# Deeper second-pass buffering with an early and a late prefetch, and finer hand-offs in the window preparation and the batch-norm statistics

A Trainium2 kernel in raw Bass, reviewed for correctness before it was run.

## The reference

~~~python
import numpy as np
import jax
import jax.numpy as jnp
def _softmax(x, axis=-1):
    return jax.nn.softmax(x, axis=axis)
def _gelu(x):
    return jax.nn.gelu(x, approximate=True)
def _silu(x):
    return jax.nn.silu(x)
def _sigmoid(x):
    return jax.nn.sigmoid(x)
def _layernorm(x, axis=-1, eps=1e-05):
    m = jnp.mean(x, axis=axis, keepdims=True)
    v = jnp.var(x, axis=axis, keepdims=True)
    return (x - m) / jnp.sqrt(v + eps)
def _scatter_add(tgt, idx, src, axis=0):
    return tgt.at[idx].add(src)
def _segment_sum(src, seg, n):
    return jax.ops.segment_sum(src, seg, n)
kernel_name = 'mk_gnn_resnorm_d1_gnn_r32_ecaa13'
def setup_inputs(seed: int=0):
    np.random.seed(seed)
    _w = jnp.asarray
    def _rec_inputs():
        import jax
        import jax.numpy as jnp
        _gk = jax.random.key(seed)
        x = -7.329e-05 + 0.9999 * jax.random.normal(jax.random.fold_in(_gk, 1), (50000, 512), jnp.float32)
        _s = jax.random.randint(jax.random.fold_in(_gk, 2), (12500,), 0, 50000, jnp.int32)
        _d = jax.random.randint(jax.random.fold_in(_gk, 3), (12500,), 0, 50000, jnp.int32)
        _loop = jnp.arange(50000, dtype=jnp.int32)
        src = jnp.concatenate([_s, _d, _loop])
        dst = jnp.concatenate([_d, _s, _loop])
        _o = jnp.argsort(dst, stable=True)
        src = src[_o]
        dst = dst[_o]
        return (x, src, dst)
    x, src, dst = _rec_inputs()
    def _L0_gnn_setup():
        import jax, jax.numpy as jnp
        import numpy as np
        N = 3125
        E = 25000
        D_IN = 512
        D_OUT = 512
        EPS = 1e-05
        key = jax.random.key(seed)
        k = jax.random.split(key, 7)
        x = jax.random.normal(k[0], (N, D_IN), dtype=jnp.float32)
        edge_index = jax.random.randint(k[1], (2, E), 0, N, dtype=jnp.int64)
        W_l = jax.random.normal(k[2], (D_OUT, D_IN), dtype=jnp.float32) * 0.02
        b_l = jnp.zeros((D_OUT,), dtype=jnp.float32)
        W_r = jax.random.normal(k[3], (D_OUT, D_IN), dtype=jnp.float32) * 0.02
        gamma = jnp.ones((D_OUT,), dtype=jnp.float32)
        beta = jnp.zeros((D_OUT,), dtype=jnp.float32)
        return {'x': x, 'edge_index': edge_index, 'W_l': W_l, 'b_l': b_l, 'W_r': W_r, 'gamma': gamma, 'beta': beta}
    _L0_gnn_all = _L0_gnn_setup()
    _L0_gnn_in = {k: v for k, v in _L0_gnn_all.items() if k in ('W_l', 'b_l', 'W_r', 'gamma', 'beta')}
    del _L0_gnn_all
    return {'x': x, 'src': src, 'dst': dst, 'L0_gnn_W_l': _L0_gnn_in['W_l'], 'L0_gnn_b_l': _L0_gnn_in['b_l'], 'L0_gnn_W_r': _L0_gnn_in['W_r'], 'L0_gnn_gamma': _L0_gnn_in['gamma'], 'L0_gnn_beta': _L0_gnn_in['beta']}
def reference(x, src, dst, L0_gnn_W_l, L0_gnn_b_l, L0_gnn_W_r, L0_gnn_gamma, L0_gnn_beta):
    import jax
    import jax.numpy as jnp
    def _L0_gnn_ref(x, edge_index, W_l, b_l, W_r, gamma, beta):
        import jax, jax.numpy as jnp
        import numpy as np
        N = 3125
        E = 25000
        D_IN = 512
        D_OUT = 512
        EPS = 1e-05
        n = x.shape[0]
        src, dst = (edge_index[0], edge_index[1])
        summed = jax.ops.segment_sum(x[src], dst, num_segments=n)
        cnt = jax.ops.segment_sum(jnp.ones((src.shape[0],), x.dtype), dst, num_segments=n)
        aggr = summed / jnp.maximum(cnt, 1.0)[:, None]
        h = aggr @ W_l.T + b_l + x @ W_r.T
        mu = jnp.mean(h, axis=0)
        var = jnp.mean(jnp.square(h - mu), axis=0)
        h_norm = (h - mu) * jax.lax.rsqrt(var + EPS) * gamma + beta
        return jax.nn.relu(h_norm)
    edge_index = jnp.stack([src, dst])
    x = _layernorm(x + _L0_gnn_ref(x, edge_index, L0_gnn_W_l, L0_gnn_b_l, L0_gnn_W_r, L0_gnn_gamma, L0_gnn_beta), axis=-1)
    return x
_drawn_inputs = setup_inputs
def setup_inputs(seed=0):
    import zlib
    import numpy as np
    out = dict(_drawn_inputs(seed))
    spreads = {'L0_gnn_b_l': (0.0, 0.1), 'L0_gnn_gamma': (1.0, 0.2), 'L0_gnn_beta': (0.0, 0.1)}
    factors = {}
    for name, (base, spread) in spreads.items():
        noise = np.random.default_rng([zlib.crc32(name.encode()), seed]).standard_normal(out[name].shape)
        drawn = base * np.exp(spread * noise) if base else spread * noise
        out[name] = jnp.asarray(drawn.astype(out[name].dtype))
    for name, factor in factors.items():
        out[name] = (out[name] * factor).astype(out[name].dtype)
    return out
~~~

## The kernel before

This version passed the check below.

Parts that the change does not touch are left out, as marked.

~~~python
from contextlib import ExitStack
import concourse.bass as bass
from concourse import mybir
ALU = mybir.AluOpType
ACT = mybir.ActivationFunctionType
AX = mybir.AxisListType
F32 = mybir.dt.float32
F32R = mybir.dt.float32r
BF16 = mybir.dt.bfloat16
I32 = mybir.dt.int32
U32 = mybir.dt.uint32
P = 128
GT = 4
GR = GT * P
WIN = 3
LOOP = 2 * GT
H2 = 4
KEPT = 2
EPS = 1e-5
def largest_divisor(n, most):
    return max(k for k in range(1, most + 1) if n % k == 0)
def kernel_body(
    nc, x, xT_whole, xT_part, src, dst, wT_l, b_l, wT_r, gamma, beta, out
):
    N, D = x.shape
    E = src.shape[0]
    KC = D // P
    TILES = -(-N // P)
    GROUPS = -(-TILES // GT)
    LAST_ROWS = N - (TILES - 1) * P
    EB = largest_divisor(E, P)
    NB = E // EB
    BP = largest_divisor(NB, P)
    BC = NB // BP
    PAIRS = (GROUPS - 1) // 2
    ROUNDS2 = (GROUPS - 1) // H2
    REST = LOOP * PAIRS
    EMPTY = 1 << 16
    assert D == KC * P and KC == GT and N < EMPTY and TILES <= 512
    assert WIN * EB >= P
    assert GROUPS % KEPT == 0 and GROUPS > 2 * H2 and N - (GROUPS - 1) * GR >= 2 * P
    assert REST + 7 >= TILES and REST + LOOP >= GROUPS * GT - GT + 1 and PAIRS >= 1
    def rows_of(i):
        return LAST_ROWS if isinstance(i, int) and i == TILES - 1 else P
    def chunk_exists(i):
        return not isinstance(i, int) or i < GROUPS * GT
    def x_chunks(base, c):
        first = c - c % GT + GT
# ... lines 49 to 61 left out
    CW = D + 8
    sum_dram = nc.dram_tensor("sum_scratch", (N, CW), F32).ap()
    mean_dram = nc.dram_tensor("mean_scratch", (N, D), F32).ap()
    h_dram = nc.dram_tensor("h_scratch", (GROUPS, P, KC, GR), F32).ap()
    def x_group(g):
        return x[bass.ds(g * GR, GR), :].rearrange("(t p) f -> p t f", p=P)
    with ExitStack() as ctx:
        def sem(name):
            return ctx.enter_context(nc.semaphore(name))
        def allocator(stack, side="left"):
            return lambda name, shape, dt: stack.enter_context(nc.sbuf_tensor(name, shape, dt, side=side))
        sb = allocator(ctx)
        def ps(name, shape, dt=F32):
            return ctx.enter_context(nc.psum_tensor(name, shape, dt))
# ... lines 76 to 132 left out
        both = allocator(ctx, "right")
        xs = both("xs", [P, 2, GT, D], F32)
        h_out = both("h_out", [P, 2, KC, GR], F32)
        hot_slot = s1("hot_slot", [P, 2, WIN, P], BF16)
        hot_dst = s1("hot_dst", [P, 2, WIN, P], BF16)
        ct = s1("ct", [P, 4, 8], F32)
        idx_u = s1("idx_u", [P, 4, 1], U32)
        spread = s1("spread", [P, 4, P], F32R)
        rows = s1("rows", [P, 2, D], F32)
        rows_hi = s1("rows_hi", [P, 2, D], F32R)
        rows_lo = s1("rows_lo", [P, 2, D], F32R)
        x_self = s1("x_self", [P, 2, D], F32)
        aggr = s1("aggr", [P, 2, D], F32)
        aT_hi = s1("aT_hi", [P, 2, KC, GR], F32R)
        aT_lo = s1("aT_lo", [P, 2, KC, GR], F32R)
        one.close()
        two = ExitStack()
        s2 = allocator(two)
        x_more = s2("x_more", [P, H2 - KEPT, GT, D], F32)
        h_more = s2("h_more", [P, H2 - KEPT, KC, GR], F32)
        r2 = s2("r2", [P, 2, KC, GR], F32)
        o2 = s2("o2", [P, 2, GT, D], F32)
        st2 = s2("st2", [P, 2, GT, 6], F32)
        mv2 = s2("mv2", [P, 2, GT, 2], F32)
        sd2 = s2("sd2", [P, 2, GT, 1], F32)
        rs2 = s2("rs2", [P, 2, GT, 1], F32)
        nm2 = s2("nm2", [P, 2, GT, 1], F32)
        two.close()
        x2 = [xs[:, b] for b in range(KEPT)] + [x_more[:, b] for b in range(H2 - KEPT)]
        h2 = [h_out[:, b] for b in range(KEPT)] + [h_more[:, b] for b in range(H2 - KEPT)]
        ph = [ps(f"ph{i}", [P, GR]) for i in range(4)]
        paT = [ps(f"paT{i}", [P, KC * P]) for i in range(2)]
        pagg = ps("pagg", [P, D])
        pslot = ps("pslot", [P, 512])
        pwin = [*paT, pagg, pslot]
        s_w = [sem(f"w{m}_loaded") for m in "lr"]
        s_ends = sem("ends_loaded")
        s_vec = sem("vec_loaded")
        s_const = sem("constants_ready")
        s_p0 = sem("prep_vector")
        s_pool0 = sem("pool_step")
        s_wa = sem("windows_copied")
        s_wh = sem("w_hi")
        s_wl = sem("w_lo")
        s_first = sem("first_blocks")
        s_win = sem("windows_picked")
        s_wu = sem("windows_read")
        s_rank = sem("ranks_summed")
        s_pv = sem("prep_vector_step")
# ... lines 182 to 246 left out
        def _(sp):
            def load_xT(g, b):
                if isinstance(g, int) and (g + 1) * GR > N:
                    sp.dma_start(xT_raw[:, b, :, 0:N - g * GR], xT_part).then_inc(s_xt[b], 16)
                else:
                    sp.dma_start(xT_raw[:, b], xT_whole[g]).then_inc(s_xt[b], 16)
            sp.dma_start(ends[:, 0], src.rearrange("(c b p) -> b c p", b=BP, p=EB)).then_inc(s_ends, 16)
            sp.dma_start(ends[:, 1], dst.rearrange("(c b p) -> b c p", b=BP, p=EB)).then_inc(s_ends, 16)
            for m, w in ((1, wT_r), (0, wT_l)):
                sp.dma_start(w_raw[:, m], w.rearrange("(c p) f -> p c f", p=P)).then_inc(s_w[m], 16)
# ... lines 257 to 261 left out
            def load_x(g, b):
                if isinstance(g, int) and (g + 1) * GR > N:
# ... lines 264 to 266 left out
                    lot.then_inc(s_x[b], 16)
                    sp.dma_start(xs[0:LAST_ROWS, b, full], x[N - LAST_ROWS:N, :]).then_inc(s_xp, 16)
                else:
                    sp.dma_start(xs[:, b], x_group(g)).then_inc(s_x[b], 16)
            sp.wait_ge(s_wl, 2 * KC)
            load_x(0, 0)
            load_x(1, 1)
            sp.wait_ge(s_flag, 1)
            with sp.If(sp.value_load(left_over[0:1, 0:1], min_val=0, max_val=E) > 0):
# ... lines 276 to 281 left out
                with sp.Fori(0, NB) as n:
# ... lines 283 to 287 left out
                    sp.dma_start(e_row[0:EB, 0:EB], dst.bitcast(U32)[bass.ds(n * EB, EB)]
                                 .rearrange("(o p) -> o p", o=1).to_broadcast([EB, EB])).then_inc(s_sl, 16)
                sp.wait_ge(s_blk, NB + 1)
                def mean_tile(d, n):
# ... lines 292 to 302 left out
            def group(g, b, after):
# ... lines 304 to 310 left out
                sp.wait_ge(s_hc, GT * g + 4 + GT)
                sp.dma_start(h_dram[g], h_out[:, b]).then_inc(s_st[b], 16)
                sp.wait_ge(s_st[b], 8 * (g - b) + 16)
                sp.sem_inc(s_stfree, 1)
            if PAIRS > 1:
                with sp.Fori(0, PAIRS - 1) as q:
                    for b in range(2):
                        group(2 * q + b, b, True)
            for g in range(2 * PAIRS - 2, GROUPS):
                group(g, g % 2, g + 2 < GROUPS)
            def load2(k, b):
                g = group_of(k)
                sp.dma_start(h2[b], h_dram[g]).then_inc(s_h2[b], 16)
                sp.dma_start(x2[b], x_group(g)).then_inc(s_x2[b], 16)
            def store2(k, b):
                g = group_of(k)
                sp.wait_ge(s_oa, 2 * k + 2)
                sp.wait_ge(s_od, 2 * k + 2)
                if cols_of(k) < GR:
                    full = cols_of(k) // P
                    sp.dma_start(out[g * GR:g * GR + full * P, :].rearrange("(t p) f -> p t f", p=P),
                                 o2[:, b, 0:full]).then_inc(s_os[b], 16)
                    sp.dma_start(out[N - LAST_ROWS:N, :], o2[0:LAST_ROWS, b, full]).then_inc(s_os[b], 16)
                else:
                    sp.dma_start(out[bass.ds(g * GR, GR), :].rearrange("(t p) f -> p t f", p=P),
                                 o2[:, b]).then_inc(s_os[b], 16)
            sp.wait_ge(s_comp, TILES)
            sp.wait_ge(s_xl, GROUPS * GT)
            for k in range(KEPT, H2):
                load2(k, k)
            for k in range(H2):
                store2(k, k % 2)
                load2(k + H2, k)
            rounds2 = (GROUPS - H2) // H2
            if rounds2 > 1:
                with sp.Fori(1, rounds2) as q:
                    for k in range(H2):
                        store2(H2 * q + k, k % 2)
                        load2(H2 * q + (k + H2), k)
            for k in range(H2 * max(rounds2, 1), GROUPS):
                store2(k, k % 2)
                if k + H2 < GROUPS:
                    load2(k + H2, k % H2)
            for b in range(2):
                sp.wait_ge(s_os[b], out_free(GROUPS + b, b))
        @block.tensor
        def _(pe):
            def product(base, c, m, hi, lo, first):
                b, fc = c // GT % 2, c % GT
                u = base + c
                cols = GR
                if isinstance(base, int):
                    cols = min(GR, N - (u // GT) * GR)
                for kc in range(KC):
                    for part, side in (("hi", hi), ("hi", lo), ("lo", hi)):
                        done = not first and kc == KC - 1 and part == "lo"
                        last = pe.matmul(ph[fc][:, 0:cols], wT[m, part][:, kc, fc * P:(fc + 1) * P],
                                         side[:, b, kc, 0:cols],
                                         start=first and kc == 0 and part == "hi" and side is hi, stop=done)
                return last
            pe.wait_ge(s_const, 2)
            pe.wait_ge(s_p0, 1)
            for c in range(BC):
                last = pe.matmul(pslot[:, 0:TILES], ones_b[0:BP, :], before[:, c, :], start=c == 0, stop=c == BC - 1)
            last.then_inc(s_first, 1)
            for j in range(WIN):
                pe.wait_ge(s_p0, 2 + j)
                if j > 0:
                    pe.wait_ge(s_wu, j)
                for a in range(4):
                    for c in range(BC):
                        last = pe.matmul(pwin[a][0:EB, 0:TILES], part_b[:, a, c, :], pick[:, j, c, :],
                                         start=c == 0, stop=c == BC - 1)
                last.then_inc(s_win, 1)
                if j == 0:
                    pe.wait_ge(s_wl, KC)
                    pe.wait_ge(s_xl, GT)
                product(0, j, "r", xT_hi, xT_lo, True)
            pe.wait_ge(s_p0, 2 + WIN)
            for j in range(WIN):
                last = pe.matmul(pwin[j][0:EB, 0:TILES], tri[0:EB, 0:EB], member[0:EB, j, :], start=True, stop=j == 0)
                for k in range(j):
                    last = pe.matmul(pwin[j][0:EB, 0:TILES], ones_b[0:EB, 0:EB], member[0:EB, k, :], start=False,
                                     stop=k == j - 1)
            last.then_inc(s_rank, 1)
            for j in range(WIN, KC):
                product(0, j, "r", xT_hi, xT_lo, True)
            pe.wait_ge(s_cov, 1)
            pe.matmul(pslot[0:1, 0:1], covered[0:EB, 0:1], ones_f[0:EB, :], start=True, stop=True).then_inc(s_covs, 1)
            pe.wait_ge(s_flag, 1)
            with pe.If(pe.value_load(left_over[0:1, 0:1], min_val=0, max_val=E) > 0):
                with pe.Fori(0, NB) as n:
                    pe.wait_ge(s_eq, 3 * n + 2)
                    pe.wait_ge(s_sg, 16 * n + 16)
                    pe.matmul(pagg[0:EB, :], same[0:EB, 0:EB], e_x[0:EB, 0:D], start=True, stop=True)
                    pe.matmul(pslot[0:EB, 0:CW - D], same[0:EB, 0:EB], e_x[0:EB, D:CW], start=True,
                              stop=True).then_inc(s_sp, 1)
            pe.wait_ge(s_tab, 1)
            def fill_slots(base, c):
# ... lines 410 to 417 left out
                for j in range(WIN):
                    last = pe.matmul(pslot[:, 3:5], hot_dst[0:EB, b, j, :], vals[0:EB, j, i, 3:5],
                                     start=j == 0, stop=j == WIN - 1)
                last.then_inc(s_comp, 1)
            def sum_rows(base, c):
                i = base + c
# ... lines 424 to 430 left out
            def transpose_aggr(base, c):
# ... lines 432 to 436 left out
                for kc in range(KC):
                    last = pe.transpose(paT[c % 2][:, kc * P:kc * P + n], aggr[0:n, c % 2, kc * P:(kc + 1) * P], ident[0:n, 0:n])
                last.then_inc(s_atr, 1)
            def slot(base, c, main):
                if exists(base + c + 7):
# ... lines 442 to 453 left out
                if main:
                    if c == 0 and isinstance(base, int):
                        pe.wait_ge(s_wl, 2 * KC)
                    if c % GT == 0:
                        pe.wait_ge(s_al, min(ready, TILES) if isinstance(ready, int) else ready)
                    product(base, c, "l", aT_hi, aT_lo, False).then_inc(s_main, 1)
            for c in range(-8, LOOP):
                slot(0, c, c >= 0)
# ... lines 462 to 466 left out
            def back(g, b, cols):
                tiles = -(-cols // P)
                for t in range(tiles):
# ... lines 470 to 474 left out
                    for fc in range(KC):
                        last = pe.transpose(ph[t][0:n, fc * P:(fc + 1) * P], r2[:, b, fc, t * P:t * P + n], ident[:])
                    last.then_inc(s_t2, 1 if t < tiles - 1 else GT - tiles + 1)
            for k in range(2):
                back(k, k, cols_of(k))
            with pe.Fori(1, PAIRS) as q:
                for b in range(2):
                    back(2 * q + b, b, GR)
            for k in range(2 * PAIRS, GROUPS):
                back(k, k % 2, GR)
        @block.scalar
        def _(act):
            def w_hi(m):
                act.wait_ge(s_w["lr".index(m)], 16)
                for kc in range(KC):
                    act.activation(wT[m, "hi"][:, kc, :], w_raw[:, "lr".index(m), kc, :], ACT.Copy).then_inc(s_wh, 1)
            def x_hi(base, c):
                i = base + c
                b, kc = c // GT % 2, c % GT
                cols = min(GR, N - (i // GT) * GR) if isinstance(i, int) else GR
                act.wait_ge(s_xt[b], 2 * base + 16 * (c // LOOP) + 16)
                if not (isinstance(i, int) and i < LOOP):
                    act.wait_ge(s_main, GT * (c // GT) + base - GT)
                act.activation(xT_hi[:, b, kc, 0:cols], xT_raw[:, b, kc, 0:cols], ACT.Copy).then_inc(s_xh, 1)
            w_hi("r")
            for c in range(GT):
                x_hi(0, c)
            w_hi("l")
            for j in range(WIN):
                act.wait_ge(s_win, j + 1)
                a = slice(0, EB)
                sh, slo, dh, dlo = (pwin[k][a, 0:TILES] for k in range(4))
                act.activation(tmp[a, 1], dlo, ACT.Copy)
                act.activation(tmp[a, 0], slo, ACT.Copy, bias=1.0)
                act.activation(vals[a, j, 0:TILES, 1], slo, ACT.Copy)
                act.activation(vals[a, j, 0:TILES, 0], sh, ACT.Copy, bias=-256.0).then_inc(s_wa, 1)
            act.sem_inc(s_hc, 4)
            act.sem_inc(s_stfree, 2)
            act.wait_ge(s_tab, 1)
            act.wait_ge(s_vec, 48)
            def self_share(base, c):
                i = base + c
                b, t, n = c // GT % 2, c % GT, rows_of(i)
                act.wait_ge(s_x[b], 2 * base + 16 * (c // LOOP) + 16)
                if n < P:
                    act.wait_ge(s_xp, 16)
                act.wait_ge(s_is, 4 * i + 4)
                if not (isinstance(i, int) and i < 2):
                    act.wait_ge(s_aggr, i - 1)
                act.activation(x_self[0:n, c % 2, :], xs[0:n, b, t, :], ACT.Copy,
                               scale=ct[0:n, c % 4, 7:8]).then_inc(s_xself, 1)
            def hi_of(base, c, bank, ready, side, done):
                i = base + c
                b, t, n = c // GT % 2, c % GT, rows_of(i)
                act.wait_ge(ready, i + 1)
                if not (isinstance(i, int) and i < LOOP):
                    act.wait_ge(s_main, GT * (c // GT) + base - GT)
                part = bank[c % 2][:, 0:KC * P].rearrange("p (c r) -> p c r", c=KC)[:, :, 0:n]
                act.activation(side[:, b, :, t * P:t * P + n], part, ACT.Copy).then_inc(done, 1)
            def rows_high(base, c):
                i = base + c
# ... lines 536 to 539 left out
                if not (isinstance(i, int) and i < 2):
                    act.wait_ge(s_agg, i - 1)
                act.activation(rows_hi[:, c % 2, :], rows[:, c % 2, :], ACT.Copy).then_inc(s_gh, 1)
            def copy_h(base, c):
                u = base + c
                b, fc = c // GT % 2, c % GT
                cols = min(GR, N - (u // GT) * GR) if isinstance(base, int) else GR
                act.wait_ge(s_main, u + 1)
                if fc == 0:
                    g1 = c // GT + (base // GT if isinstance(base, int) else q2[0])
                    act.wait_ge(s_stfree, g1 + 1)
                    act.wait_ge(s_bn, GT * g1 + GT)
                act.activation(h_out[:, b, fc, 0:cols], ph[fc][:, 0:cols], ACT.Identity,
                               bias=vec[:, 0, fc:fc + 1]).then_inc(s_hc, 1)
            q2 = [0]
            def slot(base, c, main):
                if exists(base + c + 5):
                    self_share(base, c + 5)
                for k in x_chunks(base, c):
                    x_hi(base, k)
                if exists(base + c + 4):
                    hi_of(base, c + 4, paT, s_atr, aT_hi, s_ah)
                if exists(base + c + 6):
                    rows_high(base, c + 6)
                if main:
                    copy_h(base, c)
            for c in range(-8, LOOP):
                slot(0, c, c >= 0)
            with act.Fori(1, PAIRS) as q:
                q2[0] = 2 * q
                for c in range(LOOP):
                    slot(LOOP * q, c, True)
            for c in range(GROUPS * GT - REST):
                slot(REST, c, True)
            act.wait_ge(s_bnv, 1)
            act.activation(bn_t[:, 0, :], bn_mv[:, :, 1], ACT.Sqrt, bias=eps_c[:]).then_inc(s_bns, 1)
            act.wait_ge(s_bnr, 1)
            def relu(q, k):
                g, b, cols = H2 * q + k, k % 2, cols_of(H2 * q + k)
                if not isinstance(g, int) or g >= KEPT:
                    act.wait_ge(s_h2[k % H2], loaded(q, k))
                if not isinstance(g, int) or g >= 2:
                    act.wait_ge(s_t2, GT * g - GT)
                for fc in range(KC):
                    act.activation(r2[:, b, fc, 0:cols], h2[k % H2][:, fc, 0:cols], ACT.Relu,
                                   bias=bn_bias[:, fc:fc + 1], scale=bn_scale[:, fc:fc + 1]).then_inc(s_relu, 1)
            def root(g, k):
                b = k % 2
                act.wait_ge(s_m2, GT * g + GT)
                act.activation(sd2[:, b, :, 0], mv2[:, b, :, 1], ACT.Sqrt, bias=eps_c[:]).then_inc(s_sd, 1)
            def normalise(g, k):
                b = k % 2
                act.wait_ge(s_rs, 2 * g + 2)
                if not isinstance(g, int) or g >= 2:
                    act.wait_ge(s_os[b], out_free(g, b))
                for t in range(2):
                    act.activation(o2[:, b, t, :], x2[k % H2][:, t, :], ACT.Identity, bias=nm2[:, b, t, :],
                                   scale=rs2[:, b, t, :]).then_inc(s_oa, 1)
            def step2(q, k):
                g = H2 * q + k
                if not isinstance(g, int) or g + 1 < GROUPS:
                    relu(q, k + 1)
                if not isinstance(g, int) or g > 0:
                    normalise(g - 1, k - 1)
                if not isinstance(g, int) or g < GROUPS:
                    root(g, k)
            relu(0, 0)
            for k in range(H2):
                step2(0, k)
            if ROUNDS2 > 1:
                with act.Fori(1, ROUNDS2) as q:
                    for k in range(H2):
                        step2(q, k)
            for g in range(H2 * max(ROUNDS2, 1), GROUPS + 1):
                step2(g // H2, g % H2)
        @block.vector
        def _(dve):
            steps = {s_pv: 0, s_gv: 0}
            def link(ins, s=s_pv):
                steps[s] += 1
                ins.then_inc(s, 1)
                dve.wait_ge(s, steps[s])
            dve.memset(eps_c[:], EPS)
            dve.memset(vals[:, :, :, 3:4], 1.0)
            dve.memset(ones_f[:], 1.0)
            dve.wait_ge(s_ends, 32)
            dve.wait_ge(s_const, 2)
            dve.tensor_copy(last_f[:], ends[:, 1, :, EB - 1])
            link(dve.tensor_scalar(part_i[:, 0], ends[:, 1], 1, None, ALU.add))
            link(dve.tensor_scalar(part_i[:, 2], part_i[:, 0], 8, None, ALU.logical_shift_right))
            link(dve.tensor_scalar(part_i[:, 3], part_i[:, 0], 255, None, ALU.bitwise_and))
            link(dve.tensor_scalar(part_i[:, 0], ends[:, 0], 8, None, ALU.logical_shift_right))
            link(dve.tensor_scalar(part_i[:, 1], ends[:, 0], 255, None, ALU.bitwise_and))
            link(dve.tensor_copy(part_b[:], part_i[:]))
            for c in range(BC):
                last = dve.tensor_scalar(before[:, c, :], d128[0:BP, :], last_f[:, c:c + 1], None, ALU.is_gt)
            last.then_inc(s_p0, 1)
            dve.wait_ge(s_first, 1)
            link(dve.tensor_copy(first_b[:], pslot[:, 0:TILES]))
            for j in range(WIN):
                for c in range(BC):
                    last = dve.tensor_scalar(pick[:, j, c, :], first_b[0:BP, :], block_id[0:BP, c, j:j + 1], None,
                                             ALU.is_equal)
                last.then_inc(s_p0, 1)
            a = slice(0, EB)
            for j in range(WIN):
                dve.wait_ge(s_wa, j + 1)
                dve.scalar_tensor_tensor(tmp[a, 2], pwin[0][a, 0:TILES], 256.0, tmp[a, 0], ALU.mult, ALU.add)
                dve.scalar_tensor_tensor(tmp[a, 3], pwin[2][a, 0:TILES], 256.0, tmp[a, 1],
                                         ALU.mult, ALU.add).then_inc(s_wu, 1)
                dve.wait_ge(s_wu, j + 1)
                dve.tensor_tensor(vals[a, j, 0:TILES, 4], tmp[a, 2], tmp[a, 3], ALU.is_equal)
                link(dve.tensor_tensor(dl[a, j, 0:TILES], tmp[a, 3], d128_1[a, :], ALU.subtract))
                dve.tensor_scalar(vals[a, j, 0:TILES, 2], dl[a, j, 0:TILES], float(P), None, ALU.subtract)
                link(dve.tensor_scalar(tmp[a, 4], dl[a, j, 0:TILES], 0.0, None, ALU.is_ge))
                link(dve.scalar_tensor_tensor(in_tile[a, j, :], dl[a, j, 0:TILES], float(P), tmp[a, 4],
                                              ALU.is_lt, ALU.mult))
                last = dve.scalar_tensor_tensor(member[a, j, :], vals[a, j, 0:TILES, 4], 0.5, in_tile[a, j, :],
                                                ALU.is_lt, ALU.mult)
            last.then_inc(s_p0, 1)
            dve.tensor_reduce(covered[a, 0:1], in_tile[a], AX.XY, ALU.add)
            dve.wait_ge(s_rank, 1)
            for j in range(WIN):
                last = dve.scalar_tensor_tensor(slot1[a, j, 0:TILES], pwin[j][a, 0:TILES], 1.0, member[a, j, :],
                                                ALU.add, ALU.mult)
            link(last)
            link(dve.tensor_reduce(covered[a, 1:2], slot1[a, :, 0:TILES], AX.XY, ALU.max))
            link(dve.tensor_scalar(covered[a, 1:2], covered[a, 1:2], float(P), None, ALU.is_gt))
            dve.tensor_tensor(covered[a, 0:1], covered[a, 0:1], covered[a, 1:2], ALU.subtract).then_inc(s_cov, 1)
            dve.wait_ge(s_covs, 1)
            link(dve.tensor_scalar(left_f[0:1, :], pslot[0:1, 0:1], -1.0, float(E), ALU.mult, ALU.add))
            dve.tensor_copy(left_over[0:1, :], left_f[0:1, :]).then_inc(s_flag, 1)
            dve.wait_ge(s_flag, 1)
            with dve.If(dve.value_load(left_over[0:1, 0:1], min_val=0, max_val=E) > 0):
                link(dve.memset(e_x[:], 1.0), s_gv)
                dve.memset(e_sum[:], 0.0).then_inc(s_zero, 1)
                with dve.Fori(0, NB) as n:
# ... lines 677 to 679 left out
                    dve.wait_ge(s_eq, 3 * n + 1)
                    dve.tensor_scalar(same[a, 0:EB], e_row_f[a, 0:EB], e_dst_f[a], None, ALU.is_equal).then_inc(s_eq, 1)
                    dve.wait_ge(s_eq, 3 * n + 2)
                    dve.scalar_tensor_tensor(earlier[a, 0:EB], iota_0[a, 0:EB], part_no[a], same[a, 0:EB],
                                             ALU.is_lt, ALU.mult).then_inc(s_eq, 1)
                    dve.wait_ge(s_eq, 3 * n + 3)
                    dve.tensor_reduce(repeated[a], earlier[a, 0:EB], AX.X, ALU.max).then_inc(s_er, 1)
                    dve.wait_ge(s_er, n + 1)
                    dve.scalar_tensor_tensor(e_write[a], repeated[a], float(EMPTY), e_dst_f[a], ALU.mult, ALU.add)
                    dve.wait_ge(s_sp, n + 1)
                    dve.wait_ge(s_ss, 16 * n + 16)
                    dve.tensor_tensor(e_sum[a, 0:D], pagg[a, :], e_sum[a, 0:D], ALU.add)
                    dve.tensor_tensor(e_sum[a, D:CW], pslot[a, 0:CW - D], e_sum[a, D:CW], ALU.add).then_inc(s_sa, 1)
                def mean_tile(d, n):
                    dve.wait_ge(s_ml, 16 * d + 16)
                    dve.tensor_scalar(e_count[0:n], e_sum[0:n, D:D + 1], 1.0, None, ALU.max).then_inc(s_mc, 1)
                    dve.wait_ge(s_mc, 2 * d + 1)
                    dve.reciprocal(e_count[0:n], e_count[0:n]).then_inc(s_mc, 1)
                    dve.wait_ge(s_mc, 2 * d + 2)
                    dve.tensor_scalar(e_x[0:n, 0:D], e_sum[0:n, 0:D], e_count[0:n], None, ALU.mult).then_inc(s_mm, 1)
                with dve.Fori(0, TILES - 1) as d:
                    mean_tile(d, P)
# ... lines 702 to 718 left out
            def one_hots(base, c):
# ... lines 720 to 725 left out
                for j in range(WIN):
                    last = dve.tensor_scalar(hot_dst[a, b, j, :], iota_0[a, :], dl[a, j, bass.ds(i, 1)], None, ALU.is_equal)
                last.then_inc(s_hot, 1)
            def indices(base, c):
                i = base + c
# ... lines 731 to 734 left out
                dve.scalar_tensor_tensor(ct[:, k, 5:6], ct[:, k, 0:1], 256.0, ct[:, k, 1:2], ALU.mult, ALU.add)
                dve.tensor_scalar(ct[:, k, 6:7], ct[:, k, 3:4], 1.0, None, ALU.max).then_inc(s_is, 1)
                dve.wait_ge(s_is, 4 * i + 2)
                dve.tensor_scalar(idx_u[:, k, :], ct[:, k, 5:6], float(EMPTY), None, ALU.add)
                dve.reciprocal(ct[:, k, 6:7], ct[:, k, 6:7]).then_inc(s_is, 1)
                dve.tensor_scalar(spread[:, k, :], iota_m[:], ct[:, k, 2:3], None, ALU.is_equal).then_inc(s_idx, 1)
                dve.wait_ge(s_is, 4 * i + 3)
                dve.tensor_tensor(ct[:, k, 7:8], ct[:, k, 4:5], ct[:, k, 6:7], ALU.mult).then_inc(s_is, 1)
            def mean(base, c):
                i = base + c
# ... lines 745 to 749 left out
                dve.scalar_tensor_tensor(aggr[0:n, c % 2, :], pagg[0:n, :], ct[0:n, c % 4, 6:7], x_self[0:n, c % 2, :],
                                         ALU.mult, ALU.add).then_inc(s_aggr, 1)
            def lo_of(base, c, bank, ready, hi, lo, done):
                i = base + c
# ... lines 754 to 758 left out
            def count_h(base, c):
                u = base + c
                fc = c % GT
                cols = min(GR, N - (u // GT) * GR) if isinstance(base, int) else GR
                g = c // GT + (base // GT if isinstance(base, int) else q2[0])
                dve.wait_ge(s_hc, u + 5)
                dve.bn_stats(stats[:, fc, g, :], h_out[:, c // GT % 2, fc, 0:cols]).then_inc(s_bn, 1)
            q2 = [0]
            def slot(base, c, main):
                if exists(base + c + 7):
                    indices(base, c + 7)
                if exists(base + c + 5):
                    mean(base, c + 5)
                if exists(base + c + 8):
                    one_hots(base, c + 8)
                if exists(base + c + 4):
                    lo_of(base, c + 4, paT, s_ah, aT_hi, aT_lo, s_al)
                if main:
                    count_h(base, c)
            for c in range(-8, 0):
                slot(0, c, False)
            with dve.Fori(0, PAIRS) as q:
                q2[0] = 2 * q
                for c in range(LOOP):
                    slot(LOOP * q, c, True)
            for c in range(GROUPS * GT - REST):
                slot(REST, c, True)
            dve.wait_ge(s_bn, GROUPS * GT + 8)
            dve.wait_ge(s_vec, 48)
            for fc in range(KC):
                last = dve.bn_aggr(bn_mv[:, fc, :], stats[:, fc].rearrange("p g s -> p (g s)"))
            last.then_inc(s_bnv, 1)
            dve.wait_ge(s_bns, 1)
            link(dve.reciprocal(bn_t[:, 1, :], bn_t[:, 0, :]))
            link(dve.tensor_tensor(bn_scale[:], bn_t[:, 1, :], vec[:, 1, :], ALU.mult))
            link(dve.tensor_tensor(bn_t[:, 2, :], bn_mv[:, :, 0], bn_scale[:], ALU.mult))
            dve.tensor_tensor(bn_bias[:], vec[:, 2, :], bn_t[:, 2, :], ALU.subtract).then_inc(s_bnr, 1)
            def sum_y(q, k):
                g, b, cols = H2 * q + k, k % 2, cols_of(H2 * q + k)
                tiles = -(-cols // P)
                x_in = x2[k % H2]
                if not isinstance(g, int) or g >= KEPT:
                    dve.wait_ge(s_x2[k % H2], loaded(q, k))
                for t in range(tiles):
                    n = min(P, cols - t * P)
                    dve.wait_ge(s_t2, GT * g + t + 1)
                    dve.tensor_tensor(x_in[0:n, t, :], ph[t][0:n, :], x_in[0:n, t, :],
                                      ALU.add).then_inc(s_y, 1 if t < tiles - 1 else GT - tiles + 1)
                if not isinstance(g, int) or g >= 2:
                    dve.wait_ge(s_oa, 2 * g - 2)
# ... lines 809 to 815 left out
                for t in range(tiles):
                    n = min(P, cols - t * P)
                    last = dve.bn_aggr(mv2[0:n, b, t, :], st2[0:n, b, t, :])
                    last.then_inc(s_m2, 1 if t < tiles - 1 else GT - tiles + 1)
            def invert(g, k):
                b = k % 2
# ... lines 822 to 824 left out
                dve.scalar_tensor_tensor(nm2[:, b, :, 0], mv2[:, b, :, 0], -1.0, rs2[:, b, :, 0],
                                         ALU.mult, ALU.mult).then_inc(s_rs, 1)
            def normalise(g, k):
                b = k % 2
# ... lines 829 to 832 left out
                for t in range(2, tiles):
                    n = min(P, cols_of(g) - t * P)
                    dve.tensor_scalar(o2[0:n, b, t, :], x2[k % H2][0:n, t, :], mv2[0:n, b, t, 0:1],
                                      rs2[0:n, b, t, :], ALU.subtract, ALU.mult).then_inc(
                                          s_od, 1 if t < tiles - 1 else GT - tiles + 1)
            def step2(q, k):
# ... lines 839 to 847 left out
            for b in range(KEPT):
                dve.wait_ge(s_x[b], 8 * GROUPS)
            dve.wait_ge(s_xp, 16)
            for k in range(H2):
# ... lines 852 to 859 left out
        def _(pool):
# ... lines 861 to 901 left out
            with pool.If(left > 0):
                pool.wait_ge(s_zf, 16 * TILES)
                with pool.Fori(0, NB) as n:
                    pool.wait_ge(s_sl, 48 * n + 48)
                    pool.sem_inc(s_go, 1)
                    indexed(e_x[0:EB, 0:D], x[:, :], N, e_src[0:EB, :]).then_inc(s_sg, 16)
                    indexed(e_sum[0:EB, :], sum_dram[:, :], N, e_dst[0:EB, :]).then_inc(s_ss, 16)
                    pool.wait_ge(s_sa, n + 1)
                    pool.sem_inc(s_go, 1)
                    indexed(e_sum[0:EB, :], sum_dram[:, :], N, e_write[0:EB, :], scatter=True).then_inc(s_sc, 16)
                    pool.wait_ge(s_sc, 16 * n + 16)
                    pool.sem_inc(s_blk, 1)
# ... lines 914 to 947 left out
def kernel(**inputs):
# ... lines 949 to 968 left out
    args = [nc.dram_tensor(name, a.shape, mybir.dt.from_np(a.dtype), kind="ExternalInput").ap()
            for name, a in arrays.items()]
    out = nc.dram_tensor("out", x.shape, F32, kind="ExternalOutput").ap()
# ... lines 972 to 974 left out
~~~

## The change

The second pass goes from four buffered groups to six. Two groups load as soon as the first part of the stage-one memory is free, and two more load once the last main product is done. In the preparation, the scalar and vector engines hand each window over in smaller steps, so that the vector engine starts on the destination half while the scalar engine is still copying the source half. The block-boundary comparison is issued ahead of the byte splitting, and each `bn_aggr` runs as soon as its feature chunk has its last statistics.

~~~diff
--- before.py
+++ after.py
@@ -13,10 +13,11 @@
 GT = 4
 GR = GT * P
 WIN = 3
 LOOP = 2 * GT
-H2 = 4
+H2 = 6
 KEPT = 2
+EARLY = 2
 EPS = 1e-5
 def largest_divisor(n, most):
     return max(k for k in range(1, most + 1) if n % k == 0)
 def kernel_body(
@@ -147,20 +148,22 @@
         aT_lo = s1("aT_lo", [P, 2, KC, GR], F32R)
         one.close()
         two = ExitStack()
         s2 = allocator(two)
-        x_more = s2("x_more", [P, H2 - KEPT, GT, D], F32)
-        h_more = s2("h_more", [P, H2 - KEPT, KC, GR], F32)
+        x_early = s2("x_early", [P, EARLY, GT, D], F32)
+        h_early = s2("h_early", [P, EARLY, KC, GR], F32)
+        x_late = s2("x_late", [P, H2 - KEPT - EARLY, GT, D], F32)
+        h_late = s2("h_late", [P, H2 - KEPT - EARLY, KC, GR], F32)
         r2 = s2("r2", [P, 2, KC, GR], F32)
         o2 = s2("o2", [P, 2, GT, D], F32)
         st2 = s2("st2", [P, 2, GT, 6], F32)
         mv2 = s2("mv2", [P, 2, GT, 2], F32)
         sd2 = s2("sd2", [P, 2, GT, 1], F32)
         rs2 = s2("rs2", [P, 2, GT, 1], F32)
         nm2 = s2("nm2", [P, 2, GT, 1], F32)
         two.close()
-        x2 = [xs[:, b] for b in range(KEPT)] + [x_more[:, b] for b in range(H2 - KEPT)]
-        h2 = [h_out[:, b] for b in range(KEPT)] + [h_more[:, b] for b in range(H2 - KEPT)]
+        x2 = [t[:, b] for t in (xs, x_early, x_late) for b in range(t.shape[1])]
+        h2 = [t[:, b] for t in (h_out, h_early, h_late) for b in range(t.shape[1])]
         ph = [ps(f"ph{i}", [P, GR]) for i in range(4)]
         paT = [ps(f"paT{i}", [P, KC * P]) for i in range(2)]
         pagg = ps("pagg", [P, D])
         pslot = ps("pslot", [P, 512])
@@ -335,9 +338,12 @@
                     sp.dma_start(out[bass.ds(g * GR, GR), :].rearrange("(t p) f -> p t f", p=P),
                                  o2[:, b]).then_inc(s_os[b], 16)
             sp.wait_ge(s_comp, TILES)
             sp.wait_ge(s_xl, GROUPS * GT)
-            for k in range(KEPT, H2):
+            for k in range(KEPT, KEPT + EARLY):
+                load2(k, k)
+            sp.wait_ge(s_main, GROUPS * GT)
+            for k in range(KEPT + EARLY, H2):
                 load2(k, k)
             for k in range(H2):
                 store2(k, k % 2)
                 load2(k + H2, k)
@@ -375,9 +381,10 @@
             last.then_inc(s_first, 1)
             for j in range(WIN):
                 pe.wait_ge(s_p0, 2 + j)
                 if j > 0:
-                    pe.wait_ge(s_wu, j)
+                    pe.wait_ge(s_wu, 2 * j)
+                    pe.wait_ge(s_wa, 3 * j)
                 for a in range(4):
                     for c in range(BC):
                         last = pe.matmul(pwin[a][0:EB, 0:TILES], part_b[:, a, c, :], pick[:, j, c, :],
                                          start=c == 0, stop=c == BC - 1)
@@ -503,12 +510,14 @@
             for j in range(WIN):
                 act.wait_ge(s_win, j + 1)
                 a = slice(0, EB)
                 sh, slo, dh, dlo = (pwin[k][a, 0:TILES] for k in range(4))
-                act.activation(tmp[a, 1], dlo, ACT.Copy)
-                act.activation(tmp[a, 0], slo, ACT.Copy, bias=1.0)
-                act.activation(vals[a, j, 0:TILES, 1], slo, ACT.Copy)
-                act.activation(vals[a, j, 0:TILES, 0], sh, ACT.Copy, bias=-256.0).then_inc(s_wa, 1)
+                if j > 0:
+                    act.wait_ge(s_wu, 2 * j)
+                act.activation(tmp[a, 1], dlo, ACT.Copy).then_inc(s_wa, 1)
+                act.activation(vals[a, j, 0:TILES, 0], sh, ACT.Copy, bias=-256.0)
+                act.activation(tmp[a, 0], slo, ACT.Copy, bias=1.0).then_inc(s_wa, 1)
+                act.activation(vals[a, j, 0:TILES, 1], slo, ACT.Copy).then_inc(s_wa, 1)
             act.sem_inc(s_hc, 4)
             act.sem_inc(s_stfree, 2)
             act.wait_ge(s_tab, 1)
             act.wait_ge(s_vec, 48)
@@ -570,9 +579,9 @@
                 for c in range(LOOP):
                     slot(LOOP * q, c, True)
             for c in range(GROUPS * GT - REST):
                 slot(REST, c, True)
-            act.wait_ge(s_bnv, 1)
+            act.wait_ge(s_bnv, KC)
             act.activation(bn_t[:, 0, :], bn_mv[:, :, 1], ACT.Sqrt, bias=eps_c[:]).then_inc(s_bns, 1)
             act.wait_ge(s_bnr, 1)
             def relu(q, k):
                 g, b, cols = H2 * q + k, k % 2, cols_of(H2 * q + k)
@@ -623,18 +632,18 @@
             dve.memset(vals[:, :, :, 3:4], 1.0)
             dve.memset(ones_f[:], 1.0)
             dve.wait_ge(s_ends, 32)
             dve.wait_ge(s_const, 2)
-            dve.tensor_copy(last_f[:], ends[:, 1, :, EB - 1])
+            link(dve.tensor_copy(last_f[:], ends[:, 1, :, EB - 1]))
+            for c in range(BC):
+                last = dve.tensor_scalar(before[:, c, :], d128[0:BP, :], last_f[:, c:c + 1], None, ALU.is_gt)
+            last.then_inc(s_p0, 1)
             link(dve.tensor_scalar(part_i[:, 0], ends[:, 1], 1, None, ALU.add))
             link(dve.tensor_scalar(part_i[:, 2], part_i[:, 0], 8, None, ALU.logical_shift_right))
             link(dve.tensor_scalar(part_i[:, 3], part_i[:, 0], 255, None, ALU.bitwise_and))
             link(dve.tensor_scalar(part_i[:, 0], ends[:, 0], 8, None, ALU.logical_shift_right))
             link(dve.tensor_scalar(part_i[:, 1], ends[:, 0], 255, None, ALU.bitwise_and))
             link(dve.tensor_copy(part_b[:], part_i[:]))
-            for c in range(BC):
-                last = dve.tensor_scalar(before[:, c, :], d128[0:BP, :], last_f[:, c:c + 1], None, ALU.is_gt)
-            last.then_inc(s_p0, 1)
             dve.wait_ge(s_first, 1)
             link(dve.tensor_copy(first_b[:], pslot[:, 0:TILES]))
             for j in range(WIN):
                 for c in range(BC):
@@ -642,13 +651,15 @@
                                              ALU.is_equal)
                 last.then_inc(s_p0, 1)
             a = slice(0, EB)
             for j in range(WIN):
-                dve.wait_ge(s_wa, j + 1)
-                dve.scalar_tensor_tensor(tmp[a, 2], pwin[0][a, 0:TILES], 256.0, tmp[a, 0], ALU.mult, ALU.add)
+                dve.wait_ge(s_wa, 3 * j + 1)
                 dve.scalar_tensor_tensor(tmp[a, 3], pwin[2][a, 0:TILES], 256.0, tmp[a, 1],
                                          ALU.mult, ALU.add).then_inc(s_wu, 1)
-                dve.wait_ge(s_wu, j + 1)
+                dve.wait_ge(s_wa, 3 * j + 2)
+                dve.scalar_tensor_tensor(tmp[a, 2], pwin[0][a, 0:TILES], 256.0, tmp[a, 0],
+                                         ALU.mult, ALU.add).then_inc(s_wu, 1)
+                dve.wait_ge(s_wu, 2 * j + 2)
                 dve.tensor_tensor(vals[a, j, 0:TILES, 4], tmp[a, 2], tmp[a, 3], ALU.is_equal)
                 link(dve.tensor_tensor(dl[a, j, 0:TILES], tmp[a, 3], d128_1[a, :], ALU.subtract))
                 dve.tensor_scalar(vals[a, j, 0:TILES, 2], dl[a, j, 0:TILES], float(P), None, ALU.subtract)
                 link(dve.tensor_scalar(tmp[a, 4], dl[a, j, 0:TILES], 0.0, None, ALU.is_ge))
@@ -782,13 +793,13 @@
                 for c in range(LOOP):
                     slot(LOOP * q, c, True)
             for c in range(GROUPS * GT - REST):
                 slot(REST, c, True)
-            dve.wait_ge(s_bn, GROUPS * GT + 8)
+                fc = REST + c - (GROUPS - 1) * GT
+                if fc >= 0:
+                    dve.wait_ge(s_bn, (GROUPS - 1) * GT + fc + 1 + 8)
+                    dve.bn_aggr(bn_mv[:, fc, :], stats[:, fc].rearrange("p g s -> p (g s)")).then_inc(s_bnv, 1)
             dve.wait_ge(s_vec, 48)
-            for fc in range(KC):
-                last = dve.bn_aggr(bn_mv[:, fc, :], stats[:, fc].rearrange("p g s -> p (g s)"))
-            last.then_inc(s_bnv, 1)
             dve.wait_ge(s_bns, 1)
             link(dve.reciprocal(bn_t[:, 1, :], bn_t[:, 0, :]))
             link(dve.tensor_tensor(bn_scale[:], bn_t[:, 1, :], vec[:, 1, :], ALU.mult))
             link(dve.tensor_tensor(bn_t[:, 2, :], bn_mv[:, :, 0], bn_scale[:], ALU.mult))
~~~

## The check

The check is the build for the chip, then a run in the instruction-level simulator with its race detector on. The run must end, and the outputs must be finite and agree with the reference within bounds. The ways it can end:

A. it passes
B. a data race: two accesses to the same memory (SBUF, PSUM or DRAM) that nothing orders, a PSUM bank conflict among them
C. a semaphore race: a wait that different increments can meet, or an increment or clear that is not ordered with a wait and can change what the wait sees
D. deadlock or hang: instructions wait on each other for ever, whether the build finds the cycle, the simulator stops, or the run times out
E. NaN or inf turns up in an output or on the way
F. wrong values: finite, but they differ from the reference by more than the check allows
G. a read of memory that was never written or still holds another tile's data, or an access out of bounds
H. the build refuses the kernel: no space, an operand or instruction that the hardware rules do not allow, or a check of the builder such as low-precision accumulation
I. the chip stops the program with an error

## The review, before the run

Sizes: E = 75000, EB = 125, NB = 600, BC = 5, TILES = 391, GROUPS = 98, PAIRS = 48, REST = 384.

**Second pass, H2 = 6.**
- SP: `rounds2` = 92 // 6 = 15. The loop covers q = 1..14 and loads up to k = 95. The tail k = 90..97 loads 96 and 97 into slots 0 and 1.
- ACT: ROUNDS2 = 16, so its tail is g = 96..98.
- H2 is even, so `k % 2` still matches the group's parity. `x2[-1 % 6]` is slot 5, as it should be.
- `loaded` and `out_free` are not shown. They are assumed to be written in terms of H2.

**Overlay.**
- `x_early` and `h_early` take the 32 KiB that `x_more` and `h_more` had, behind the same waits.
- The late pair waits for `s_main` at 392. The count is 8 + 47·8 + 8 = 392, so it is reached exactly. By then PE has finished every stage-one read. The remaining `copy_h` and `count_h` touch `h_out`, `ph`, `vec` and `stats`.
- `r2` and `o2` move up 32 KiB, but they are written only after `s_bnr`.
- Stage two is about 96 KiB. The visible s1 tensors are about 57 KiB, and three xT buffers would add 48 KiB, so space looks safe.
- SP owes the main loop nothing while it waits, so no cycle appears.

**Batch norm.** After tail slot c, `s_bn` reaches 393 + c. The wait asks for 388 + (c − 4) + 1 + 8 = 393 + c. Four increments of `s_bnv` meet `wait_ge(s_bnv, KC)`. Safe.

**Early `before`.** `last_f` is now linked before it is read. `part_b` is linked before the first `pick` increment of `s_p0`, which PE awaits. Safe.

**Window hand-off.** ACT now raises `s_wa` three times per window:
- 3j+1 after `tmp[a, 1]`;
- 3j+2 after `tmp[a, 0]`, which also covers the `sh` read before it;
- 3j+3 after `act.activation(vals[a, j, 0:TILES, 1], slo, ACT.Copy)`.

DVE waits only for 3j+1 and 3j+2. ACT's wait `s_wu >= 2*j` protects `tmp` from the next window. The next window's matmuls are held by `pe.wait_ge(s_wa, 3*j)`, which is 3 at j = 1 and 6 at j = 2. That closes windows 0 and 1.

**Last window: the place that deserves the least trust.** For j = 2 the closing read of `slo` gives the ninth increment. The largest waits are 8 on DVE and 6 on PE, so nothing in the changed code waits for 9. An untouched hidden wait would be sized for the old total of 3.

- `slo` is `pwin[1]`, which is `paT[1]`.
- PE's next writer of that bank is the rank loop at j = 1: `pe.matmul(pwin[j][0:EB, 0:TILES], tri[0:EB, 0:EB], ...)`.
- Its only guard is `pe.wait_ge(s_p0, 2 + WIN)`. DVE raises that after the last `member`, having observed `s_wa` at 8 only.
- The `product` calls in between bring no later ACT signal. The `s_wl` and `s_xl` waits sit at j = 0 and concern earlier work.

So an ACT read and a PE write of the same partitions and columns of `paT[1]` have no order. In the old code the single `s_wa` increment sat on ACT's last copy, and DVE waited for it, so `s_p0` carried the order.

The Trainium skill's "PSUM — Partial Sum Buffer" page says that two engines on one bank and quadrant at once collide, and that the hardware does not arbitrate.

DVE has several operations left after 8, so the copy will probably finish first and the values would come out right. That is timing and not an ordering, and a race detector should report it.

The same ninth operation writes `vals[a, 2, :, 1]`, which `fill_slots` reads later. No visible wait orders that pair either: `s_tab` comes through a chain that never saw 9. The PSUM pair comes first.

A `pe.wait_ge(s_wa, 3 * WIN)` before the rank matmuls would close both.

Chances: A 8%, B 84%, C 2%, D 2%, E 0.5%, F 1%, G 1%, H 1%, I 0.5%.

Forecast: B

## The result

The version failed with a data race.

~~~text
PsumBankConflict: PSUM bank conflict (core 0): PE WRITE(paT1) and the earlier Activation READ(paT1) both use PSUM bank 5, partitions 0-31, and nothing orders them: the earlier instruction is Activation instruction #24 and engine PE is only synchronized with Activation instructions through #23. Two engines may not access one 2048-byte PSUM bank within the same 32-partition quadrant at the same time, reads included and whether or not their bytes overlap (here partitions 0-124 on Activation and 0-124 on PE): the bank is one single-ported RAM per partition and the hardware does not arbitrate. On trn2 the NEFF runs to completion and NRT reports TRAINIUM_NC_ERROR_TYPE_PSUM_COLLISION (NRT_EXEC_COMPLETED_WITH_ERR, code 1004), a colliding read can return corrupted data and a colliding Activation or DVE write is mostly dropped; measured for every pairing of a PE write, an Activation read or write and a DVE read or write in one block, clean across quadrants and across banks. Order the two with a semaphore wait, or put them on different banks. (neuron-cc's scheduler fences such pairs, in a pass concourse does not run; Tile serializes the accesses to each PSUM bank.)
Prior Instruction I-2200 : ACT Activation out=[dt.bfloat16@vals_set+4705:[[7056, 125], [6, 391]]] in=[dt.float32@paT1_set:[[512, 125], [1, 391]], 0, 1, 0] func=ActivationFunctionType.Copy  update:S[windows_copied]++1
Current Instruction I-610 :  PE Matmult out=[dt.float32@paT1_set:[[512, 125], [1, 391]]] in=[dt.bfloat16@member_set+391:[[1173, 125], [1, 391]], dt.bfloat16@tri_set:[[128, 125], [1, 125]]] start_tensor_calc=True stop_tensor_calc=False tile_size=(128, 128) tile_position=(0, 0) 
~~~

## The repair

A later version passed the same check. Against the failing version:

~~~diff
--- before.py
+++ after.py
@@ -388,18 +388,19 @@
                     for c in range(BC):
                         last = pe.matmul(pwin[a][0:EB, 0:TILES], part_b[:, a, c, :], pick[:, j, c, :],
                                          start=c == 0, stop=c == BC - 1)
                 last.then_inc(s_win, 1)
                 if j == 0:
                     pe.wait_ge(s_wl, KC)
                     pe.wait_ge(s_xl, GT)
                 product(0, j, "r", xT_hi, xT_lo, True)
             pe.wait_ge(s_p0, 2 + WIN)
+            pe.wait_ge(s_wa, 3 * WIN)
             for j in range(WIN):
                 last = pe.matmul(pwin[j][0:EB, 0:TILES], tri[0:EB, 0:EB], member[0:EB, j, :], start=True, stop=j == 0)
                 for k in range(j):
                     last = pe.matmul(pwin[j][0:EB, 0:TILES], ones_b[0:EB, 0:EB], member[0:EB, k, :], start=False,
                                      stop=k == j - 1)
             last.then_inc(s_rank, 1)
             for j in range(WIN, KC):
                 product(0, j, "r", xT_hi, xT_lo, True)
             pe.wait_ge(s_cov, 1)
~~~

## Why

The fault is in the window hand-off, at the third and last window.

ACT runs four copies per window, as before, and now raises `s_wa` three times. For j = 2 the order is:
1. `tmp[a, 1]` from `dlo`, which raises `s_wa` to 7.
2. `vals[a, j, 0:TILES, 0]` from `sh`, with no increment.
3. `tmp[a, 0]` from `slo`, which raises it to 8.
4. `act.activation(vals[a, j, 0:TILES, 1], slo, ACT.Copy).then_inc(s_wa, 1)`, which raises it to 9.

`slo` is `pwin[1]`, and `pwin = [*paT, pagg, pslot]`, so copy 4 reads `paT1`.

DVE waits for `3 * j + 1` = 7 and `3 * j + 2` = 8, and for nothing higher. It then computes `member[a, j, :]` and raises `s_p0` for the fifth time: one for `before`, three for `pick`, one for `member`. PE passes `pe.wait_ge(s_p0, 2 + WIN)` on that fifth increment. Its own `pe.wait_ge(s_wa, 3 * j)` reached only 6. So PE enters the rank loop knowing of ACT's work up to the eighth increment, and at j = 1 it writes `pwin[1]`.

The tool's numbers agree. ACT issues 4 copies in `w_hi("r")`, 4 in `x_hi`, 4 in `w_hi("l")` and 12 for the windows. Number 24 is the last copy of window 2, and number 23 is the `tmp[a, 0]` copy with the eighth increment. The message says PE is synchronized through #23.

The addresses agree too. In `vals_set+4705` the row of 7056 elements splits into three windows of 2352, and 4705 = 2·2352 + 1, which is window 2, column 1. On the PE side, `member_set+391` is j = 1. The matmul with `tri_set`, started and not stopped, is that trip's first. With four `ph` tensors ahead of it, `paT1` is bank 5.

Windows 0 and 1 are safe, because PE waits for 3 and 6 before it refills the banks. The old version was safe at every window: the one increment sat on ACT's last copy, and DVE waited for it before it raised `s_wu`, on which PE waited between windows, and the fifth `s_p0`. Moving DVE to an earlier point removed the order that PE had inherited for the rank loop, and nothing replaced it after the last window.

The repair is one line, `pe.wait_ge(s_wa, 3 * WIN)`, placed before the rank matmuls. It waits for 9, the increment on the closing copy itself, so PE writes `paT1` only after ACT has read it. That is a true order, and it cures the fault. ACT reaches 9 without waiting for any rank result, so the wait cannot close a cycle.

The same line puts every later PE read of `vals` after ACT's write of column 1, so any use PE makes of it in `fill_slots` is ordered as well. The failing run stopped at the bank conflict and does not show whether the `vals` pair was also unordered; part of `fill_slots` and the raiser of `s_tab` are not printed.

The repair leaves the other changes as they were, and that version passed: H2 = 6, the early and late buffers, the `s_main` wait, the earlier `before`, and the per-chunk `bn_aggr`. They have nothing to do with this failure.

## On a chip

It could do harm on a chip: the Trainium skill's "PSUM — Partial Sum Buffer" page reports that a TensorE write meeting a ScalarE read in one bank and quadrant raises a collision error (status 1004) and that the colliding read mostly returns wrong data. By the code, DVE has seven more instructions to run between the eighth increment and PE's release, while ACT has one copy left, so the two would probably miss each other. That is timing only, and no chip run is shown.

## The review in hindsight

The review was right in cause, place and letter. The deciding step was to list the increments against the waits at the last trip: "For j = 2 the closing read of `slo` gives the ninth increment. The largest waits are 8 on DVE and 6 on PE". From there it followed `slo` to `paT[1]` and to PE's next writer of that bank, the rank loop at j = 1, which is the pair the tool names. It also proposed the line that the repair adds.

One statement went further than the printed code. It said `s_tab` "comes through a chain that never saw 9", but the instruction that raises `s_tab` is not printed, nor is the part of `fill_slots` that would read column 1, so the second race on `vals` was a suspicion and not a finding. The forecast did not depend on it.

## What to carry to other kernels

When one increment at the end of a batch is split into several so that a consumer can start early, list every party that took its order from the old wait, including those that got it through the consumer. Here PE inherited its order from DVE, and lost it when DVE stopped waiting for the last copy.

Check the last trip separately. A guard such as `3 * j` at the head of the next trip does nothing for the last trip. Where code after the loop reuses that trip's buffers, check what orders it after the final increment.
